# A change to a kernel

A Trainium2 kernel in raw Bass. Each change is traced through the code before it is run; then its result is given, and at the end why.

## The inputs

From the reference program:

~~~python
kernel_name = 'mk_seq_postln_d2_jaxref_r8_13f19a'
~~~

The reference program's inputs, by name, type and shape:

~~~text
L0_attn_x: float32 [4, 512, 128]
L0_attn_W_DQ: float32 [128, 32]
L0_attn_W_UQ: float32 [32, 128]
L0_attn_W_QR: float32 [32, 64]
L0_attn_W_DKV: float32 [128, 32]
L0_attn_W_UK: float32 [32, 128]
L0_attn_W_UV: float32 [32, 128]
L0_attn_W_KR: float32 [128, 4]
L0_attn_W_O: float32 [128, 128]
L0_ffn_router_w: float32 [128, 8]
L0_ffn_router_b: float32 [8]
L0_ffn_routed_w1: float32 [8, 128, 64]
L0_ffn_routed_w3: float32 [8, 128, 64]
L0_ffn_routed_w2: float32 [8, 64, 128]
L0_ffn_shared_w1: float32 [2, 128, 64]
L0_ffn_shared_w3: float32 [2, 128, 64]
L0_ffn_shared_w2: float32 [2, 64, 128]
L1_attn_Wr: float32 [1024, 128]
L1_attn_br: float32 [1024]
L1_attn_Wk: float32 [1024, 128]
L1_attn_bk: float32 [1024]
L1_attn_Wv: float32 [1024, 128]
L1_attn_bv: float32 [1024]
L1_attn_Wo: float32 [128, 1024]
L1_attn_bo: float32 [128]
L1_attn_time_decay: float32 [1024]
L1_attn_U: float32 [1024]
L1_ffn_gate_w: float32 [128, 8]
L1_ffn_W1: float32 [8, 128, 512]
L1_ffn_W2: float32 [8, 512, 128]
L1_ffn_W3: float32 [8, 128, 512]
L1_ffn_dom: float32 [8, 128]
~~~

## The kernel

This version passes the check below. Parts that the changes do not touch are left out, as marked.

~~~python
import math
from contextlib import ExitStack
import numpy as np
import concourse.bass as bass
from concourse import mybir
F32 = mybir.dt.float32
BF16 = mybir.dt.bfloat16
U32 = mybir.dt.uint32
I32 = mybir.dt.int32
ALU = mybir.AluOpType
ACT = mybir.ActivationFunctionType
B, S, D = 4, 512, 128
P = 128
TB = S // P
H, DH, DR, DL = 16, 8, 4, 32
DQK = DH + DR
# ... lines 17 to 33 left out
QK_SCALE = 1.0 / math.sqrt(DQK)
P_MIN, P_MAX = math.exp(-80.0 * QK_SCALE), math.exp(80.0 * QK_SCALE)
# ... lines 36 to 39 left out
def runs(order):
    out, at = [], 0
    while at < len(order):
        n = 1
        while at + n < len(order) and order[at + n] == order[at] + n:
            n += 1
        out.append((at, n))
# ... lines 47 to 55 stand in the diff
    def did(self, ins):
        ins.then_inc(self.sem, 1)
        self.n += 1
    def settle(self):
        self.eng.wait_ge(self.sem, self.first + self.n)
    def close(self):
        assert self.n == self.total, (self.n, self.total)
def network(nc, a, out):
    top = ExitStack()
    with top:
        def sb(name, shape, dt=F32, ctx=top):
            return ctx.enter_context(nc.sbuf_tensor(name, shape, dt))
        def sem(name):
            return top.enter_context(nc.semaphore(name))
        x_tok = sb("x_tok", [P, B * TB, D])
        x_feat = sb("x_feat", [P, B * S])
        x_pad = sb("x_pad", [P, B, S + 2])
        xn = sb("xn", [P, TB, D])
        x_sum = sb("x_sum", [P, TB, D])
# ... lines 75 to 80 left out
        ident = sb("ident", [P, P])
# ... lines 82 to 93 left out
        w_o = sb("w_o", [P, D])
# ... lines 95 to 98 left out
        w2_0 = sb("w2_0", [P, PAIRS, D])
        pair_sel = sb("pair_sel", [E8, RP, P])
        w_rwkv = {q: sb(f"w_{q}", [P, CH]) for q in "kvr"}
        w_out = sb("w_out", [P, CT, D])
        cols = sb("cols", [P, 5, CT])
        bo = sb("bo", [P, TB, D])
# ... lines 105 to 108 left out
        tail = top.enter_context(nc.psum_tensor("tail", [P, S], F32))
        pv = top.enter_context(nc.psum_tensor("pv", [P, S], F32))
        sc = [top.enter_context(nc.psum_tensor(f"sc{u}", [P, 3 * S], F32)) for u in range(2)]
        bank = [sc[k // 3][:, (k % 3) * S:(k % 3 + 1) * S] for k in range(6)]
        q_split = nc.dram_tensor("q_split", [B, 3, DQK * H, S], BF16).ap()
        k_split = nc.dram_tensor("k_split", [B, 3, DQK * H, S], BF16).ap()
        x_sorted = nc.dram_tensor("x_sorted", [SLOTS, D], F32).ap()
        y_sorted = nc.dram_tensor("y_sorted", [SLOTS, D], F32).ap()
# ... lines 117 to 120 left out
        stack_loaded = [sem(f"stack_loaded{u}") for u in range(2)]
        const_ready = sem("const_ready")
        v_const = sem("v_const")
        fold_mm, fold_ready = sem("fold_mm"), sem("fold_ready")
        qc_mm, kc_mm, rope_mm, v_mm = sem("qc_mm"), sem("kc_mm"), sem("rope_mm"), sem("v_mm")
        rope_ready, rot_ready = sem("rope_ready"), sem("rot_ready")
# ... lines 127 to 133 stand in the diff
        tail_read = {n: sem(f"tail_read{n}") for n in range(1, 5)}
        step = {n: sem(f"dve_step{n}") for n in range(1, 5)}
        var_ready = {n: sem(f"var_ready{n}") for n in range(1, 5)}
        rstd_ready = {n: sem(f"rstd_ready{n}") for n in range(1, 5)}
# ... lines 138 to 168 left out
        def residual_on_vector(dve, n, b, use):
            dve.wait_ge(tail_full[n], b * TAIL_USES[n] + use + 1)
            nc.vector.tensor_tensor(x_sum[:, :, :], tail[:, :].rearrange("p (t d) -> p t d", t=TB),
                                    x_tok[:, bass.ds(b * TB, TB), :], ALU.add).then_inc(tail_read[n], 1)
            dve.wait_ge(tail_read[n], b * TAIL_USES[n] + use + 1)
        def norm_on_vector(dve, n, b, steps):
            for t in range(TB):
                steps.did(nc.vector.bn_stats(stats[:, t, :], x_sum[:, t, :]))
            wait_apart(dve, steps.sem, steps.first + steps.n)
            for t in range(TB):
                steps.did(nc.vector.bn_aggr(mv[:, t, :], stats[:, t, :]))
            steps.settle()
            nc.vector.tensor_scalar(var_e[:, :], mv[:, :, 1], LN_EPS, None, ALU.add).then_inc(var_ready[n], 1)
            dve.wait_ge(rstd_ready[n], b + 1)
            if n < 4:
                dve.wait_ge(tail_full[n], b * TAIL_USES[n])
                dve.wait_ge(tok_stored[n], b)
            else:
                dve.wait_ge(out_stored, b * 16)
            for t in range(TB):
                ins = nc.vector.tensor_scalar(xn[:, t, :], x_sum[:, t, :], mv[:, t, 0:1], rstd[:, t:t + 1],
                                              ALU.subtract, ALU.mult)
                if t < TB - 1:
# ... lines 192 to 198 stand in the diff
            if n < 4:
                pool.wait_ge(xn_ready[n], b + 1)
                nc.gpsimd.tensor_copy(x_tok[:, bass.ds(b * TB, TB), :], xn[:, :, :]).then_inc(tok_stored[n], 1)
        def turn_norm_on_tensor(pe, n, b, use):
            pe.wait_ge(xn_ready[n], b + 1)
            pe.wait_ge(tail_read[n], b * TAIL_USES[n] + use)
            for t in range(TB):
                ins = pe.transpose(tail[:, t * P:(t + 1) * P], xn[:, t, :], ident[:, :])
            ins.then_inc(tail_full[n], 1)
        def router_on_tensor(pe, n, b, w):
            pe.wait_ge(cur_ready[n], b + 1)
            pe.wait_ge(tail_read[n], b * TAIL_USES[n])
            for t in range(TB):
                ins = pe.matmul(tail[:, t * E8:(t + 1) * E8], x_cur[:, t * P:(t + 1) * P], w[:, :],
                                start=True, stop=True)
            ins.then_inc(tail_full[n], 1)
        def router_on_vector(dve, n, b, steps, bias):
            dve.wait_ge(tail_full[n], b * TAIL_USES[n] + 1)
            src = tail[:, 0:TB * E8]
            dst = lg[:, :, :].rearrange("p t e -> p (t e)")
            if bias is None:
                nc.vector.tensor_copy(dst, src).then_inc(tail_read[n], 1)
            else:
                nc.vector.tensor_tensor(dst, src, bias, ALU.add).then_inc(tail_read[n], 1)
            wait_apart(dve, tail_read[n], b * TAIL_USES[n] + 1)
# ... lines 224 to 229 left out
            steps.settle()
            steps.did(nc.vector.tensor_copy(mif[:, :, :].rearrange("p k t -> p t k"), mi[:, :, 0:2]))
            steps.settle()
            io = iota8[:, :].rearrange("p (t e) -> p t e", t=TB)
            for k, oh in enumerate((oh1, oh2)):
                steps.did(nc.vector.tensor_tensor(
                    oh[:, :, :], io, mif[:, k, :].unsqueeze(2).to_broadcast([P, TB, E8]), ALU.is_equal))
            dve.wait_ge(tanh_ready[n], b + 1)
            steps.did(nc.vector.tensor_scalar(g1[:, :], tg[:, :], 0.5, 0.5, ALU.mult, ALU.add))
            steps.did(nc.vector.tensor_scalar(g2[:, :], tg[:, :], -0.5, 0.5, ALU.mult, ALU.add))
            steps.settle()
            for oh, g in ((oh1, g1), (oh2, g2)):
                steps.did(nc.vector.tensor_tensor(oh[:, :, :], oh[:, :, :],
                                                  g[:, :].unsqueeze(2).to_broadcast([P, TB, E8]), ALU.mult))
            steps.settle()
# ... lines 245 to 247 left out
        def router_on_scalar(act, n, b):
            act.wait_ge(diff_ready[n], b + 1)
            nc.scalar.activation(tg[:, :], mdiff[:, :], ACT.Tanh, scale=0.5).then_inc(tanh_ready[n], 1)
        with ExitStack() as one:
            wdq = sb("wdq", [DL, D], ctx=one)
            wdkv = sb("wdkv", [DL, D], ctx=one)
            wuq = sb("wuq", [DL, 2 * P], ctx=one)
            wukv = sb("wukv", [DL, 2 * P], ctx=one)
            f_q = sb("f_q", [P, P], ctx=one)
            f_k = sb("f_k", [P, P], ctx=one)
            f_v = sb("f_v", [P, P], ctx=one)
            f_ra = sb("f_ra", [P, P], ctx=one)
# ... lines 260 to 281 stand in the diff
                attn_loads = ((wdq[:, :], a["wdq"]), (wdkv[:, :], a["wdkv"]), (wuq[:, :], a["wuq"]),
                              (wukv[:, :], a["wukv"]), (f_ra[:, P // 2:], a["wkr_a"]), (f_rb[:, P // 2:], a["wkr_b"]))
                for dst, src in attn_loads:
                    sp.dma_start(dst, src).then_inc(ld_attn, 16)
                for b in range(B):
                    sp.dma_start(x_feat[:, b * S:(b + 1) * S], a["x_feat"][:, b * S:(b + 1) * S]).then_inc(ld_xf[b], 16)
# ... lines 288 to 294 stand in the diff
                for b in range(B):
                    u = b % 2
                    sp.wait_ge(part2_ready, 3 * b + 3)
                    sp.wait_ge(part1_ready, 3 * b + 3)
                    sp.wait_ge(part0_ready, 3 * b + 3)
                    c = DH * H
                    for dram, k, lo in ((q_split, 0, 0), (k_split, 1, P // 2)):
                        rows = dram[b].rearrange("s r c -> r s c")
                        sp.dma_start(rows[0:c], part[u][k][:, :, :]).then_inc(split_stored[b], 16)
                        sp.dma_start(rows[c:], part[u][2][lo:lo + P // 2, :, :]).then_inc(split_stored[b], 16)
                    sp.wait_ge(split_stored[b], 4 * 16)
                    if b >= 2:
                        sp.wait_ge(scores_ready, H * (b - 1))
                    for dst, dram, order in ((q_st[u], q_split, Q_PART), (k_st[u], k_split, K_PART)):
                        rows = dram[b].rearrange("s (k h) c -> (s k) h c", h=H)
                        for at, n in runs(order):
                            sp.dma_start(dst[at * DQK:(at + n) * DQK, :, :],
                                         rows[order[at] * DQK:(order[at] + n) * DQK]).then_inc(stack_loaded[u], 16)
                for dst, src in ((r0_w[:, :], a["r0_w"]), (r0_b[:, :], a["r0_b"]), (w1_0[:, :, :], a["w1_0"]),
                                 (w3_0[:, :, :], a["w3_0"]), (w2_0[:, :, :], a["w2_0"]), (pair_sel[:, :, :], a["pair_sel"])):
                    sp.dma_start(dst, src).then_inc(ld_ffn0, 16)
                for dst, src in ((w_rwkv["k"][:, :], a["wk"]), (w_rwkv["v"][:, :], a["wv"]), (w_rwkv["r"][:, :], a["wr"]),
                                 (w_out[:, :, :], a["w_out"]), (cols[:, :, :], a["cols"]), (bo[:, :, :], a["bo"]),
                                 (trem[:, :], a["trem"])):
                    sp.dma_start(dst, src).then_inc(ld_rwkv, 16)
                for dst, src in ((g_w[:, :], a["g_w"]), (dom[:, :], a["dom"])):
# ... lines 321 to 329 stand in the diff
                nc.gpsimd.memset(x_pad[:, :, S + 1:S + 2], 0.0).then_inc(const_ready, 1)
                for b in range(B):
                    u = b % 2
                    pool.wait_ge(rope_ready, 2 * b + 2)
# ... lines 334 to 337 left out
                        pool.wait_ge(part1_ready, 3 * b + k + 1)
                        nc.gpsimd.tensor_tensor(part[u][k][:, 2, :], res[k][:, :], part[u][k][:, 1, :], ALU.subtract)\
                            .then_inc(part2_ready, 1)
                pool.wait_ge(const_ready, 4)
# ... lines 342 to 353 stand in the diff
                pe.wait_ge(ld_attn, 8 * 16)
                pe.matmul(bank[0][:, 0:2 * P], wdq[:, :], wuq[:, :], start=True, stop=True).then_inc(fold_mm, 1)
                pe.matmul(bank[1][:, 0:2 * P], wdkv[:, :], wukv[:, :], start=True, stop=True).then_inc(fold_mm, 1)
                pe.wait_ge(fold_ready, 5)
                for b in range(B):
# ... lines 359 to 361 left out
                    pe.matmul(bank[0], f_q[:, :], x, start=True, stop=True).then_inc(qc_mm, 1)
                    pe.matmul(bank[1], f_k[:, :], x, start=True, stop=True).then_inc(kc_mm, 1)
                    pe.wait_ge(rope_ready, 2 * b)
                    pe.matmul(bank[2], f_ra[:, :], x, start=True, stop=True).then_inc(rope_mm, 1)
                    pe.matmul(bank[3], f_rb[:, :], x, start=True, stop=True).then_inc(rope_mm, 1)
                    pe.wait_ge(v_stored, b)
                    for t in range(TB):
                        ins = pe.matmul(bank[4][:, t * P:(t + 1) * P], x[:, t * P:(t + 1) * P], f_v[:, :],
                                        start=True, stop=True)
                    ins.then_inc(v_mm, 1)
                pe.wait_ge(part0_ready, 3 * B)
                pe.wait_ge(rope_ready, 2 * B)
# ... lines 374 to 427 stand in the diff
                half = P // 2
                for dst, src in ((f_q[:, :], bank[0][:, 0:P]), (f_ra[:, 0:half], bank[0][:, P:P + half]),
                                 (f_rb[:, 0:half], bank[0][:, P + half:2 * P]), (f_k[:, :], bank[1][:, 0:P]),
                                 (f_v[:, :], bank[1][:, P:2 * P])):
                    nc.scalar.copy(dst, src).then_inc(fold_ready, 1)
                for b in range(B):
                    u = b % 2
                    if b >= 2:
                        act.wait_ge(split_stored[b - 2], 4 * 16)
                    for k, ready, src in ((0, qc_mm, bank[0]), (1, kc_mm, bank[1]), (2, rot_ready, rot[:, :])):
# ... lines 438 to 467 stand in the diff
                    u = b % 2
                    dve.wait_ge(rot_ready, b)
                    dve.wait_ge(rope_mm, 2 * b + 1)
                    dve.wait_ge(ld_attn, 8 * 16)
                    nc.vector.tensor_tensor(ra[:, :], bank[2], cos[:, :], ALU.mult).then_inc(rope_ready, 1)
                    dve.wait_ge(rope_mm, 2 * b + 2)
                    nc.vector.tensor_tensor(rb[:, :], bank[3], sin[:, :], ALU.mult).then_inc(rope_ready, 1)
                    dve.wait_ge(part2_ready, 3 * b)
                    for k, src in enumerate((bank[0], bank[1], rot[:, :])):
                        dve.wait_ge(part0_ready, 3 * b + k + 1)
                        nc.vector.tensor_tensor(res[k][:, :], src, part[u][k][:, 0, :], ALU.subtract)\
# ... lines 479 to 515 stand in the diff
            hid = sb("hid", [P, PAIRS, S], ctx=two)
            g_t = sb("g_t", [E8, S], ctx=two)
            FFN0_STEPS = ROUTER_STEPS + NORM_STEPS
            h1, h3, gb = (bank[0], bank[1]), (bank[2], bank[3]), (bank[4], bank[5])
# ... lines 520 to 525 left out
            def _(pe):
                pe.wait_ge(ld_ffn0, 6 * 16)
                with pe.Fori(0, B) as b:
                    tails = b * TAIL_USES[2]
# ... lines 530 to 543 left out
                    pe.wait_ge(tail_read[2], tails + 1)
                    for t in range(TB):
                        ins = pe.transpose(tail[0:E8, t * P:(t + 1) * P], gates[:, t, :], ident[:, :])
                    ins.then_inc(tail_full[2], 1)
# ... lines 548 to 554 left out
                    for t in range(TB):
                        for m in range(PAIRS):
                            ins = pe.matmul(tail[:, t * P:(t + 1) * P], hid[:, m, t * P:(t + 1) * P], w2_0[:, m, :],
                                            start=(m == 0), stop=(m == PAIRS - 1))
                    ins.then_inc(tail_full[2], 1)
                    turn_norm_on_tensor(pe, 2, b, 3)
            @block.scalar
            def _(act):
                with act.Fori(0, B) as b:
                    tails = b * TAIL_USES[2]
                    act.wait_ge(h3_ready[2], b * PAIRS)
                    nc.scalar.copy(x_cur[:, :], x_feat[:, bass.ds(b * S, S)]).then_inc(cur_ready[2], 1)
                    for m in range(PAIRS):
# ... lines 568 to 572 left out
                        if m == 1:
                            act.wait_ge(tail_full[2], tails + 2)
                            act.wait_ge(gb_ready, b * RP)
                            nc.scalar.copy(g_t[:, :], tail[0:E8, :]).then_inc(gt_ready, 1)
                            act.wait_ge(gt_ready, b + 1)
                            nc.scalar.copy(tg[0:1, 0:1], tg[0:1, 0:1]).then_inc(tail_read[2], 1)
                    act.wait_ge(tail_full[2], tails + 4)
                    nc.scalar.copy(x_pad[:, bass.ds(b, 1), 1:S + 1], tail[:, :].unsqueeze(1)).then_inc(tail_read[2], 1)
            @block.vector
            def _(dve):
                dve.wait_ge(ld_ffn0, 6 * 16)
                with dve.Fori(0, B) as b:
                    steps = Steps(dve, step[2], b * FFN0_STEPS, FFN0_STEPS)
                    router_on_vector(dve, 2, b, steps, r0_b[:, :])
                    for m in range(PAIRS):
                        w = m % 2
                        dve.wait_ge(silu_ready[2], b * PAIRS + m + 1)
                        src = sil[w][:, :]
                        if m == 0:
                            dve.wait_ge(tail_full[2], b * TAIL_USES[2])
                        if m < RP:
                            dve.wait_ge(gb_ready, b * RP + m + 1)
                            nc.vector.tensor_tensor(sg[w][:, :], src, gb[w], ALU.mult).then_inc(gs_ready, 1)
                            dve.wait_ge(gs_ready, b * RP + m + 1)
                            src = sg[w][:, :]
                        dve.wait_ge(h3_ready[2], b * PAIRS + m + 1)
                        nc.vector.tensor_tensor(hid[:, m, :], src, h3[w], ALU.mult).then_inc(hid_ready[2], 1)
# ... lines 600 to 602 left out
        with ExitStack() as three:
# ... lines 604 to 609 left out
            ones = sb("ones", [P, S], ctx=three)
# ... lines 611 to 638 left out
            def _(pool):
                def tile(b, c):
                    w, n = c % 2, b * CT + c
                    pool.wait_ge(vb_ready, n + 1)
                    pool.wait_ge(e_ready, n + 1)
                    if not first(b, c, 2):
                        pool.wait_ge(num_ready, n - 1)
                    nc.gpsimd.tensor_tensor(euv[w][:, :], e_u[w], val[w][:, :], ALU.mult).then_inc(euv_ready, 1)
                    pool.wait_ge(sb_ready, n + 1)
                    if not first(b, c, CT):
                        pool.wait_ge(y_ready, n + 1 - CT)
                    nc.gpsimd.tensor_tensor(den[:, c % CT, :], sum_e[w][:, :], e_u[w], ALU.add).then_inc(den_ready, 1)
                    pool.wait_ge(sum_ev_ready, n + 1)
                    pool.wait_ge(euv_ready, n + 1)
                    if c % CT == 0 and not first(b, c, CT):
                        pool.wait_ge(half_out, b + 1)
                    if c % CT == HALF and not first(b, c, CT):
                        pool.wait_ge(tail_full[3], b * TAIL_USES[3])
                    nc.gpsimd.tensor_tensor(num[:, c % CT, :], sum_ev[w][:, :], euv[w][:, :], ALU.add).then_inc(num_ready, 1)
# ... lines 658 to 668 left out
            def _(pe):
                pe.wait_ge(ld_rwkv, 7 * 16)
                pe.wait_ge(wout_ready, 1)
                def project(b, c):
                    w, n = c % 2, b * CT + c
                    cs = slice(c % CT * P, (c % CT + 1) * P)
                    if not first(b, c, 2):
                        pe.wait_ge(karg_ready, n - 1)
                        pe.wait_ge(eu0_ready, n - 1)
                    if c % CT == 0:
                        pe.wait_ge(mixed, (b + c // CT) * 2 + 1)
                    pe.matmul(kb_[w], w_rwkv["k"][:, cs], mix["k"][:, :], start=True, stop=True).then_inc(k_ready, 1)
                    if not first(b, c, 2):
                        pe.wait_ge(vb_ready, n - 1)
                    if c % CT == 0:
                        pe.wait_ge(mixed, (b + c // CT) * 2 + 2)
                    pe.matmul(vb_[w], w_rwkv["v"][:, cs], mix["v"][:, :], start=True, stop=True).then_inc(v_ready, 1)
                    if not first(b, c, 2):
                        pe.wait_ge(th_ready, n - 1)
                    if c % CT == 0:
                        pe.wait_ge(mix_ready, b + c // CT + 1)
                    pe.matmul(rb_[w], w_rwkv["r"][:, cs], mix["r"][:, :], start=True, stop=True).then_inc(r_ready, 1)
                def output(b, c):
                    if c == 0:
                        pe.wait_ge(tail_read[3], b * TAIL_USES[3])
# ... lines 694 to 699 left out
                    if c == CT - 1:
                        ins.then_inc(tail_full[3], 1)
# ... lines 702 to 724 left out
            def _(act):
# ... lines 726 to 728 left out
                def tile(b, c):
                    w, n, cc = c % 2, b * CT + c, c % CT
                    act.wait_ge(karg_ready, n + 1)
                    if not first(b, c, 2):
                        act.wait_ge(sb_ready, n - 1)
                        act.wait_ge(ev_ready, n - 1)
                        act.wait_ge(den_ready, n - 1)
                    nc.scalar.activation(e_w[w], karg[w][:, :], ACT.Exp).then_inc(e0_ready, 1)
                    nc.scalar.activation(e_u[w], kb_[w], ACT.Exp, bias=ubk[:, cc:cc + 1]).then_inc(eu0_ready, 1)
                    act.wait_ge(v_ready, n + 1)
                    if not first(b, c, 2):
                        act.wait_ge(euv_ready, n - 1)
                    nc.scalar.activation(val[w][:, :], vb_[w], ACT.Identity, bias=col("bv", cc)).then_inc(vb_ready, 1)
                    act.wait_ge(r_ready, n + 1)
                    if not first(b, c, 2):
                        act.wait_ge(gated_ready, n - 1)
                    nc.scalar.activation(th[w][:, :], rb_[w], ACT.Tanh, bias=brh[:, cc:cc + 1], scale=0.5)\
                        .then_inc(th_ready, 1)
                def invert(b, k):
# ... lines 748 to 751 left out
                    nc.scalar.activation(den[:, hs, :], den[:, hs, :], ACT.Exp, scale=-1.0).then_inc(inv_ready, 1)
                def body(b, last):
# ... lines 754 to 761 left out
                    act.wait_ge(tail_full[3], b * TAIL_USES[3] + 2)
                    nc.scalar.copy(x_feat[:, bass.ds(b * S, S)], tail[:, :]).then_inc(tail_read[3], 1)
# ... lines 764 to 772 left out
            def _(dve):
                dve.wait_ge(ld_rwkv, 7 * 16)
                dve.wait_ge(const_ready, 4)
                nc.vector.memset(ones[:, :], 1.0).then_inc(setup, 1)
# ... lines 777 to 779 left out
                nc.vector.tensor_scalar(wneg[:, :], cols[:, COLS["td"], :], 0.0, -1.0, ALU.max, ALU.mult).then_inc(setup, 1)
                nc.vector.tensor_tensor(ubk[:, :], cols[:, COLS["u"], :], cols[:, COLS["bk"], :], ALU.add).then_inc(setup, 1)
                nc.vector.tensor_scalar(brh[:, :], cols[:, COLS["br"], :], 0.5, None, ALU.mult).then_inc(setup, 1)
# ... lines 783 to 787 left out
                def interpolate(b):
                    if not isinstance(b, int) or b:
                        dve.wait_ge(r_ready, b * CT)
                    for k, q in enumerate("kvr"):
                        eps = MIX[q]
                        nc.vector.tensor_scalar(mtmp[:, :], x_pad[:, bass.ds(b, 1), 2:S + 2].rearrange("p o s -> p (o s)"),
                                                1.0 - eps, None, ALU.mult).then_inc(after_scaled, 1)
# ... lines 795 to 808 left out
                def sums(b, c):
# ... lines 810 to 817 left out
                    nc.vector.tensor_tensor_scan(sum_e[w][:, 1:S], ones[:, 0:S - 1], e_w[w][:, 0:S - 1], 0.0,
                                                 ALU.mult, ALU.add).then_inc(sb_ready, 1)
# ... lines 820 to 822 left out
                    nc.vector.tensor_tensor(ev[w][:, :], e_w[w], val[w][:, :], ALU.mult).then_inc(ev_ready, 1)
# ... lines 824 to 828 left out
                    nc.vector.tensor_tensor_scan(sum_ev[w][:, 1:S], ones[:, 0:S - 1], ev[w][:, 0:S - 1], 0.0,
                                                 ALU.mult, ALU.add).then_inc(sum_ev_ready, 1)
# ... lines 831 to 836 left out
                def divide(b, c):
                    dve.wait_ge(gated_ready, b * CT + c + 1)
                    dve.wait_ge(inv_ready, b * 2 + c // HALF + 1)
                    nc.vector.tensor_tensor(num[:, c, :], num[:, c, :], den[:, c, :], ALU.mult).then_inc(y_ready, 1)
# ... lines 841 to 872 left out
        with ExitStack() as four:
# ... lines 874 to 923 left out
            def _(sp):
                for dst, src in ((before_tri, "before_tri"), (tile_no, "tile_no"), (thr, "thr")):
                    sp.dma_start(dst[:, :], a[src]).then_inc(ld_route, 16)
# ... lines 927 to 933 left out
                def load(s, w, wait):
                    if wait:
                        sp.wait_ge(xt_full, s - 1)
                    sp.dma_start(x_in[w][:, :], x_sorted[bass.ds(s * P, P), :]).then_inc(x_loaded[w], 16)
                def store(s, w):
                    sp.wait_ge(y_done, s + 1)
                    sp.dma_start(y_sorted[bass.ds(s * P, P), :], y_out[w][:, :]).then_inc(y_stored[w], 16)
# ... lines 941 to 955 left out
            def _(pool):
                pool.wait_ge(slot_ready, 1)
                pool.wait_ge(cleared, (SLOTS // P * D // ZW) * 16)
# ... lines 959 to 976 left out
            def _(pe):
# ... lines 978 to 985 left out
                pe.matmul(bank[0][:, 0:NT * E8], before_tri[:, :], picks, start=True, stop=True).then_inc(ranks_ready, 1)
                pe.matmul(bank[3][:, 0:NT * E8], one_row[:, :], picks, start=True, stop=True).then_inc(ranks_ready, 1)
# ... lines 988 to 993 left out
                def turn_in(s, half, w):
                    pe.wait_ge(x_loaded[w], (half + 1) * 16)
                    pe.wait_ge(xe_ready, s)
                    pe.transpose(tail[:, 0:P], x_in[w][:, :], ident[:, :]).then_inc(xt_full, 1)
# ... lines 998 to 1040 left out
            def _(act):
                act.wait_ge(diff_ready[4], 1)
                nc.scalar.activation(tgA[:, :], diffA[:, :], ACT.Tanh, scale=0.5).then_inc(tanh_ready[4], 1)
# ... lines 1044 to 1047 left out
                def copy_turned(s, w):
                    act.wait_ge(ht_full, s + 1)
                    act.wait_ge(down_ready[4], two_back(s))
                    nc.scalar.copy(hid_t[w][:, :], pv[:, :]).then_inc(ht_done, 1)
# ... lines 1052 to 1060 left out
            def _(dve):
                n = [0]
                def did(ins):
                    ins.then_inc(route_step, 1)
                    n[0] += 1
                def settle():
                    dve.wait_ge(route_step, n[0])
# ... lines 1068 to 1133 left out
                def shift_in(s, w):
                    e = dve.value_load(owner[0:1, bass.ds(s, 1)], min_val=0, max_val=E8 - 1)
                    dve.wait_ge(xt_full, s + 1)
                    dve.wait_ge(h3_ready[4], two_back(s))
                    nc.vector.tensor_scalar(xe[w][:, :], tail[:, 0:P], dom[:, bass.ds(e, 1)], None, ALU.add)\
                        .then_inc(xe_ready, 1)
                def hidden(s, w):
# ... lines 1141 to 1143 left out
                    nc.vector.tensor_tensor(hid[w][:, :], sil[w][:, :], h3[w], ALU.mult).then_inc(hid_ready[4], 1)
                def take_down(s, half, w):
                    dve.wait_ge(down_ready[4], s + 1)
                    dve.wait_ge(y_stored[w], half * 16)
                    nc.vector.tensor_copy(y_out[w][:, :], down[w][:, 0:D]).then_inc(y_done, 1)
# ... lines 1149 to 1165 left out
                for b in range(B):
                    steps = Steps(dve, step[4], b * COMBINE_STEPS, COMBINE_STEPS)
# ... lines 1168 to 1170 left out
                    for t in range(TB):
                        n_t = b * TB + t
                        steps.did(nc.vector.scalar_tensor_tensor(x_sum[:, t, :], y_got[0][:, n_t, :], gate[:, 0, n_t:n_t + 1],
                                                                 x_tok[:, n_t, :], ALU.mult, ALU.add))
                    steps.settle()
                    for t in range(TB):
                        n_t = b * TB + t
                        nc.vector.scalar_tensor_tensor(x_sum[:, t, :], y_got[1][:, n_t, :], gate[:, 1, n_t:n_t + 1],
                                                       x_sum[:, t, :], ALU.mult, ALU.add).then_inc(acc_ready, 1)
                    dve.wait_ge(acc_ready, (b + 1) * TB)
                    norm_on_vector(dve, 4, b, steps)
                    steps.close()
def _constants():
    inv = np.float32(THETA) ** (-np.arange(0, DR, 2, dtype=np.float32) / np.float32(DR))
    ang = np.arange(S, dtype=np.float32)[:, None] * inv.astype(np.float32)
# ... lines 1186 to 1197 stand in the diff
        "thr": np.tile(np.arange(B * TB, dtype=np.float32) * P, (P, 1)),
        "iota_nt": np.tile(np.arange(E8, dtype=np.float32), (P, B * TB, 1)),
        "trem": np.tile(np.float32(S) - np.arange(1, S + 1, dtype=np.float32), (P, 1)),
    }
def _lay_out(i):
    x = i["L0_attn_x"].reshape(B * S, D)
    swap = np.arange(DR) ^ 1
    qr = i["L0_attn_W_QR"].reshape(DL, H, DR)
    kr = i["L0_attn_W_KR"]
    def feature_major(w, width):
        return w.reshape(w.shape[0], H, width).transpose(0, 2, 1).reshape(w.shape[0], H * width)
    def pairs_up(routed, shared):
        w = np.concatenate([routed, shared])
        return w.transpose(1, 0, 2).reshape(D, PAIRS, P)
    w2 = np.concatenate([i["L0_ffn_routed_w2"], i["L0_ffn_shared_w2"]])
    return {
        "x_tok": x, "x_feat": x.T,
        "wdq": i["L0_attn_W_DQ"].T, "wdkv": i["L0_attn_W_DKV"].T,
        "wuq": np.concatenate([feature_major(i["L0_attn_W_UQ"], DH), feature_major(i["L0_attn_W_QR"], DR),
                               feature_major(qr[:, :, swap].reshape(DL, H * DR), DR)], axis=1),
        "wukv": np.concatenate([feature_major(i["L0_attn_W_UK"], DH), i["L0_attn_W_UV"]], axis=1),
        "wkr_a": np.repeat(kr, H, axis=1), "wkr_b": np.repeat(kr[:, swap], H, axis=1),
        "w_o": i["L0_attn_W_O"],
        "r0_w": i["L0_ffn_router_w"], "r0_b": np.tile(i["L0_ffn_router_b"], (P, TB)),
        "w1_0": pairs_up(i["L0_ffn_routed_w1"], i["L0_ffn_shared_w1"]),
        "w3_0": pairs_up(i["L0_ffn_routed_w3"], i["L0_ffn_shared_w3"]),
        "w2_0": w2.reshape(PAIRS, P, D).transpose(1, 0, 2),
        "wk": i["L1_attn_Wk"].T, "wv": i["L1_attn_Wv"].T, "wr": i["L1_attn_Wr"].T,
        "w_out": i["L1_attn_Wo"].T.reshape(CT, P, D).transpose(1, 0, 2),
        "cols": np.stack([i[n].reshape(CT, P).T for n in
                          ("L1_attn_bk", "L1_attn_bv", "L1_attn_br", "L1_attn_time_decay", "L1_attn_U")], axis=1),
        "bo": np.tile(i["L1_attn_bo"], (P, TB, 1)),
# ... lines 1230 to 1232 left out
def kernel(**inputs):
    import concourse.bacc as bacc
    from concourse.bass_utils import run_bass_kernel_spmd as run
    arrays = _lay_out({k: np.asarray(v) for k, v in inputs.items()})
# ... lines 1237 to 1239 left out
    for name, value in arrays.items():
        value = np.ascontiguousarray(value)
        feed["in_" + name] = value
        aps[name] = nc.dram_tensor("in_" + name, value.shape, mybir.dt.from_np(value.dtype), kind="ExternalInput").ap()
    out = nc.dram_tensor("out", (B, S, D), F32, kind="ExternalOutput").ap()
    network(nc, aps, out)
    return run(nc, [feed], core_ids=[0]).results[0]["out"]
~~~

## The check

Each version is built for the chip and then run in the instruction-level simulator with its race detector on. The run must end, and the outputs must be finite and agree with the reference within bounds. A version can fail by a data race, a semaphore race, a deadlock, NaN or inf, wrong values, a read of memory that it has not written, or a refusal by the build. The simulator fills memory that was never written with NaN and refuses most reads of bytes that still belong to an earlier tile.

## Change 1, to the kernel above

~~~diff
--- before.py
+++ after.py
@@ -47,9 +47,10 @@
         at += n
     return out
 STACK_DMAS = len(runs(Q_PART)) + len(runs(K_PART))
-KB_AT = (0, 512, 1024, 896)
-KB_LEN = tuple(S - P * kb for kb in range(TB))
-SC = 1280
+LATER_AT = (S, 2 * S, 2 * S - P)
+def score_block(k, q):
+    return k * P if q == k else LATER_AT[k] + (q - k - 1) * P
+SC = TB * (TB + 1) // 2 * P
 class Steps:
     def __init__(self, eng, sem, first, total):
         self.eng, self.sem, self.first, self.total, self.n = eng, sem, first, total, 0
@@ -127,7 +128,6 @@
         part0_ready, res_ready = sem("part0_ready"), sem("res_ready")
         part1_ready, part2_ready = sem("part1_ready"), sem("part2_ready")
         v_stored = sem("v_stored")
-        v_cur_ready = sem("v_cur_ready")
         scores_ready, exp_ready, probs_ready, pv_ready = (sem(n) for n in ("scores_ready", "exp_ready", "probs_ready", "pv_ready"))
         pv_read = sem("pv_read")
         tail_full = {n: sem(f"tail_full{n}") for n in range(1, 5)}
@@ -192,7 +192,7 @@
                     steps.did(ins)
             ins.then_inc(xn_ready[n], 1)
         NORM_STEPS = 2 * TB + (TB - 1)
-        TAIL_USES = {1: TB + 3, 2: 4, 3: 2, 4: 1}
+        TAIL_USES = {1: 3, 2: 4, 3: 2, 4: 1}
         def norm_on_pool(pool, n, b):
             pool.wait_ge(var_ready[n], b + 1)
             nc.gpsimd.tensor_tensor(rstd[:, :], var_e[:, :], m_half[:, :], ALU.pow).then_inc(rstd_ready[n], 1)
@@ -260,22 +260,22 @@
             f_rb = sb("f_rb", [P, P], ctx=one)
             cos = sb("cos", [P, S], ctx=one)
             sin = sb("sin", [P, S], ctx=one)
-            tri = sb("tri", [P, 2 * P], ctx=one)
+            upper = sb("upper", [P, S], ctx=one)
             ra = sb("ra", [P, S], ctx=one)
             rb = sb("rb", [P, S], ctx=one)
             rot = sb("rot", [P, S], ctx=one)
             res = [sb(f"res{k}", [P, S], ctx=one) for k in range(3)]
             part = [[sb(f"part{u}{k}", [P, 3, S], BF16, ctx=one) for k in range(3)] for u in range(2)]
-            v_all = sb("v_all", [P, B * TB, D], ctx=one)
-            v_cur = sb("v_cur", [P, TB, H, 32], ctx=one)
+            v_one = sb("v_one", [P, B * TB, H, DH + 1], ctx=one)
             q_st = [sb(f"q_st{u}", [STACK, H, S], BF16, ctx=one) for u in range(2)]
             k_st = [sb(f"k_st{u}", [STACK, H, S], BF16, ctx=one) for u in range(2)]
-            probs = [sb(f"probs{u}", [P, SC], ctx=one) for u in range(2)]
-            o_feat = sb("o_feat", [P, S], ctx=one)
+            probs = [sb(f"probs{u}", [P, SC], ctx=one) for u in range(4)]
             rden = sb("rden", [P, TB, 4], ctx=one)
             o_tok = sb("o_tok", [P, TB, D], ctx=one)
             o_t = sb("o_t", [P, S], ctx=one)
-            ATT_STEPS = 2 * H + 4 + NORM_STEPS
+            ATT_STEPS = H // 4 + NORM_STEPS
+            HH = 2 * H
+            TURN_OUT, PROJECT, RESIDUAL, TURN_NORM = H + 5, H + 6, H + 7, H + 11
             block = one.enter_context(nc.Block())
             @block.sync
             def _(sp):
@@ -288,7 +288,7 @@
                     if b == 0:
                         sp.dma_start(cos[:, :], a["cos"]).then_inc(ld_attn, 16)
                         sp.dma_start(sin[:, :], a["sin"]).then_inc(ld_attn, 16)
-                for dst, src in ((w_o[:, :], a["w_o"]), (ident[:, :], a["ident"]), (tri[:, :], a["tri"]),
+                for dst, src in ((w_o[:, :], a["w_o"]), (ident[:, :], a["ident"]), (upper[:, :], a["upper"]),
                                  (iota8[:, :], a["iota8"])):
                     sp.dma_start(dst, src).then_inc(ld_x, 16)
                 sp.dma_start(x_tok[:, :, :], a["x_tok"].rearrange("(n p) d -> p n d", p=P)).then_inc(ld_x, 16)
@@ -321,9 +321,7 @@
                     sp.dma_start(dst, src).then_inc(ld_gate, 16)
             @block.gpsimd
             def _(pool):
-                nc.gpsimd.memset(v_cur[:, :, :, :], 0.0).then_inc(v_const, 1)
-                pool.wait_ge(v_const, 1)
-                nc.gpsimd.memset(v_cur[:, :, :, DH:DH + 1], 1.0).then_inc(v_const, 1)
+                nc.gpsimd.memset(v_one[:, :, :, DH:DH + 1], 1.0).then_inc(v_const, 1)
                 nc.gpsimd.memset(m_half[:, :], -0.5).then_inc(const_ready, 1)
                 nc.gpsimd.memset(zeros[:, :], 0.0).then_inc(const_ready, 1)
                 nc.gpsimd.memset(x_pad[:, :, 0:1], 0.0).then_inc(const_ready, 1)
@@ -342,12 +340,6 @@
                 with pool.Fori(0, B // 2) as pair:
                     for u in range(2):
                         b = pair * 2 + u
-                        pool.wait_ge(v_stored, B)
-                        pool.wait_ge(v_const, 2)
-                        pool.wait_ge(pv_ready, b * H)
-                        nc.gpsimd.tensor_copy(v_cur[:, :, :, 0:DH],
-                                              v_all[:, bass.ds(b * TB, TB), :].rearrange("p t (h d) -> p t h d", h=H))\
-                            .then_inc(v_cur_ready, 1)
                         norm_on_pool(pool, 1, b)
             @block.tensor
             def _(pe):
@@ -374,54 +366,60 @@
                 pe.wait_ge(res_ready, 3 * B)
                 pe.wait_ge(v_stored, B)
                 pe.wait_ge(ld_x, 5 * 16)
+                pe.wait_ge(v_const, 1)
                 with pe.Fori(0, B // 2) as pair:
-                    for u in range(2):
+                    def scores(m):
+                        u, h = m // H, m % H
+                        if h == 0:
+                            pe.wait_ge(stack_loaded[u], (pair + 1) * (16 * STACK_DMAS))
+                        pe.wait_ge(exp_ready, pair * HH + max(m - 1, 0))
+                        for k in range(TB):
+                            for lo, hi in ((k, k + 1), (k + 1, TB)):
+                                if lo < hi:
+                                    at = score_block(k, lo)
+                                    ins = pe.matmul(sc[m % 2][:, at:at + (hi - lo) * P], k_st[u][:, h, k * P:(k + 1) * P],
+                                                    q_st[u][:, h, lo * P:hi * P], start=True, stop=True)
+                        ins.then_inc(scores_ready, 1)
+                    def values(m):
+                        h, g, j = m % H, m // 4, m % 4
+                        pe.wait_ge(probs_ready, pair * (2 * HH) + 2 * (m + 1))
+                        if j == 0:
+                            pe.wait_ge(pv_read, pair * (HH // 4) + max(g - 1, 0))
+                        for t in range(TB):
+                            at = ((g % 2 * TB + t) * 4 + j) * (DH + 1)
+                            for k in range(t + 1):
+                                block_at = score_block(k, t)
+                                v = v_one[:, bass.ds(pair * (2 * TB) + (m // H * TB + k), 1), h, :]
+                                ins = pe.matmul(pv[:, at:at + DH + 1], probs[j][:, block_at:block_at + P],
+                                                v.rearrange("p o c -> p (o c)"), start=(k == 0), stop=(k == t))
+                        ins.then_inc(pv_ready, 1)
+                    def turn_out(u):
                         b = pair * 2 + u
-                        tails = b * TAIL_USES[1]
-                        def scores(h):
-                            w = h % 2
-                            pe.wait_ge(exp_ready, b * H + max(h - 1, 0))
-                            for kb in range(TB):
-                                ins = pe.matmul(sc[w][:, KB_AT[kb]:KB_AT[kb] + KB_LEN[kb]],
-                                                k_st[u][:, h, kb * P:(kb + 1) * P], q_st[u][:, h, kb * P:S],
-                                                start=True, stop=True)
-                            ins.then_inc(scores_ready, 1)
-                        def values(h):
-                            j = h % 4
-                            pe.wait_ge(probs_ready, b * H + h + 1)
-                            if j == 0:
-                                pe.wait_ge(pv_read, b * 4 + h // 4)
-                            for kb in range(TB):
-                                ins = pe.matmul(pv[32 * j:32 * j + 32, kb * P:S], v_cur[:, kb, h, :],
-                                                probs[h % 2][:, KB_AT[kb]:KB_AT[kb] + KB_LEN[kb]],
-                                                start=(kb == 0), stop=(kb == TB - 1))
-                            ins.then_inc(pv_ready, 1)
-                        def turn_group(g):
-                            pe.wait_ge(pv_read, b * 4 + g + 1)
-                            pe.wait_ge(tail_read[1], tails + g)
-                            for t in range(TB):
-                                ins = pe.transpose(tail[:, t * P:(t + 1) * P], o_feat[:, t * P:(t + 1) * P], ident[:, :])
-                            ins.then_inc(tail_full[1], 1)
-                        pe.wait_ge(stack_loaded[u], (pair + 1) * (16 * STACK_DMAS))
-                        pe.wait_ge(v_cur_ready, b + 1)
-                        scores(0)
-                        for h in range(1, H + 1):
-                            if h < H:
-                                scores(h)
-                            if h > 4 and h % 4 == 1:
-                                turn_group(h // 4 - 1)
-                            values(h - 1)
-                        turn_group(3)
-                        pe.wait_ge(tail_read[1], tails + 4)
+                        pe.wait_ge(pv_read, (b + 1) * (H // 4))
+                        pe.wait_ge(tail_read[1], b * TAIL_USES[1])
                         for t in range(TB):
                             ins = pe.transpose(tail[:, t * P:(t + 1) * P], o_tok[:, t, :], ident[:, :])
                         ins.then_inc(tail_full[1], 1)
-                        pe.wait_ge(tail_read[1], tails + 5)
+                    def project(u):
+                        pe.wait_ge(tail_read[1], (pair * 2 + u) * TAIL_USES[1] + 1)
                         for t in range(TB):
                             ins = pe.matmul(tail[:, t * P:(t + 1) * P], o_t[:, t * P:(t + 1) * P], w_o[:, :],
                                             start=True, stop=True)
                         ins.then_inc(tail_full[1], 1)
-                        turn_norm_on_tensor(pe, 1, b, 6)
+                    for m in range(HH + 2):
+                        if m < HH:
+                            scores(m)
+                        if m == TURN_OUT:
+                            turn_out(0)
+                        if m == PROJECT:
+                            project(0)
+                        if m == TURN_NORM:
+                            turn_norm_on_tensor(pe, 1, pair * 2, 2)
+                        if m >= 2:
+                            values(m - 2)
+                    turn_out(1)
+                    project(1)
+                    turn_norm_on_tensor(pe, 1, pair * 2 + 1, 2)
             @block.scalar
             def _(act):
                 act.wait_ge(fold_mm, 2)
@@ -438,30 +436,30 @@
                         act.wait_ge(ready, b + 1)
                         nc.scalar.copy(part[u][k][:, 0, :], src).then_inc(part0_ready, 1)
                     act.wait_ge(v_mm, b + 1)
-                    nc.scalar.copy(v_all[:, b * TB:(b + 1) * TB, :], bank[4].rearrange("p (t d) -> p t d", t=TB))\
+                    nc.scalar.copy(v_one[:, b * TB:(b + 1) * TB, :, 0:DH], bank[4].rearrange("p (t h d) -> p t h d", t=TB, h=H))\
                         .then_inc(v_stored, 1)
                     for k in range(3):
                         act.wait_ge(res_ready, 3 * b + k + 1)
                         nc.scalar.copy(part[u][k][:, 1, :], res[k][:, :]).then_inc(part1_ready, 1)
                 with act.Fori(0, B // 2) as pair:
-                    for u in range(2):
+                    def keep_turned(u):
+                        act.wait_ge(tail_full[1], (pair * 2 + u) * TAIL_USES[1] + 1)
+                        nc.scalar.copy(o_t[:, :], tail[:, :]).then_inc(tail_read[1], 1)
+                    def keep_features(u):
                         b = pair * 2 + u
-                        tails = b * TAIL_USES[1]
-                        for h in range(H + 1):
-                            if h < H:
-                                act.wait_ge(scores_ready, b * H + h + 1)
-                                act.wait_ge(pv_ready, b * H + max(h - 1, 0))
-                                nc.scalar.activation(probs[h % 2][:, :], sc[h % 2][:, 0:SC], ACT.Exp, scale=QK_SCALE)\
-                                    .then_inc(exp_ready, 1)
-                            if h > 0 and h % 4 == 0:
-                                g = h // 4 - 1
-                                act.wait_ge(pv_ready, b * H + h)
-                                act.wait_ge(tail_full[1], tails + g)
-                                nc.scalar.copy(o_feat[:, :], pv[:, :]).then_inc(pv_read, 1)
-                        act.wait_ge(tail_full[1], tails + 5)
-                        nc.scalar.copy(o_t[:, :], tail[:, :]).then_inc(tail_read[1], 1)
-                        act.wait_ge(tail_full[1], tails + 7)
+                        act.wait_ge(tail_full[1], b * TAIL_USES[1] + 3)
                         nc.scalar.copy(x_feat[:, bass.ds(b * S, S)], tail[:, :]).then_inc(tail_read[1], 1)
+                    for m in range(HH):
+                        act.wait_ge(scores_ready, pair * HH + (m + 1))
+                        act.wait_ge(pv_ready, pair * HH + max(m - 3, 0))
+                        nc.scalar.activation(probs[m % 4][:, :], sc[m % 2][:, 0:SC], ACT.Exp, scale=QK_SCALE)\
+                            .then_inc(exp_ready, 1)
+                        if m == TURN_OUT:
+                            keep_turned(0)
+                        if m == TURN_NORM:
+                            keep_features(0)
+                    keep_turned(1)
+                    keep_features(1)
             @block.vector
             def _(dve):
                 for b in range(B):
@@ -479,37 +477,38 @@
                             .then_inc(res_ready, 1)
                 dve.wait_ge(ld_x, 5 * 16)
                 with dve.Fori(0, B // 2) as pair:
-                    for u in range(2):
-                        b = pair * 2 + u
-                        tails = b * TAIL_USES[1]
-                        steps = Steps(dve, step[1], b * ATT_STEPS, ATT_STEPS)
-                        def clip_and_mask(h):
-                            p = probs[h % 2]
-                            dve.wait_ge(exp_ready, b * H + h + 1)
-                            steps.did(nc.vector.tensor_scalar(p[:, :], p[:, :], P_MIN, P_MAX, ALU.max, ALU.min))
-                            steps.settle()
-                            diag = p[:, 0:2 * S].rearrange("p (k c) -> p k c", c=S)[:, :, 0:P]
-                            steps.did(nc.vector.tensor_tensor(
-                                diag, diag, tri[:, :].rearrange("p (k c) -> p k c", c=P), ALU.mult))
-                            pair_23 = p[:, KB_AT[3]:KB_AT[2] + P]
-                            nc.vector.tensor_tensor(pair_23, pair_23, tri[:, :], ALU.mult).then_inc(probs_ready, 1)
-                        def normalise(g):
-                            dve.wait_ge(tail_full[1], tails + g + 1)
-                            t4 = tail[:, :].rearrange("p (t j c) -> p t j c", t=TB, j=4)
-                            steps.did(nc.vector.reciprocal(rden[:, :, :], t4[:, :, :, DH]))
-                            steps.settle()
-                            ov = o_tok[:, :, :].rearrange("p t (h d) -> p t h d", d=DH)[:, :, 4 * g:4 * g + 4, :]
-                            nc.vector.tensor_tensor(ov, t4[:, :, :, 0:DH],
-                                                    rden[:, :, :].unsqueeze(3).to_broadcast([P, TB, 4, DH]), ALU.mult)\
-                                .then_inc(tail_read[1], 1)
-                        for h in range(H):
-                            clip_and_mask(h)
-                            if h >= 6 and h % 4 == 2:
-                                normalise(h // 4 - 1)
-                        normalise(3)
-                        residual_on_vector(dve, 1, b, 5)
-                        norm_on_vector(dve, 1, b, steps)
-                        steps.close()
+                    steps = [Steps(dve, step[1], (pair * 2 + u) * ATT_STEPS, ATT_STEPS) for u in range(2)]
+                    def clip_and_mask(m):
+                        p = probs[m % 4]
+                        dve.wait_ge(exp_ready, pair * HH + (m + 1))
+                        nc.vector.tensor_scalar(p[:, S:SC], p[:, S:SC], P_MIN, P_MAX, ALU.max, ALU.min).then_inc(probs_ready, 1)
+                        nc.vector.scalar_tensor_tensor(p[:, 0:S], p[:, 0:S], P_MIN, upper[:, :], ALU.max, ALU.min)\
+                            .then_inc(probs_ready, 1)
+                    def normalise(g):
+                        u, gh = g // (H // 4), g % (H // 4)
+                        dve.wait_ge(pv_ready, pair * HH + 4 * (g + 1))
+                        width = TB * 4 * (DH + 1)
+                        t4 = pv[:, g % 2 * width:(g % 2 + 1) * width].rearrange("p (t j c) -> p t j c", t=TB, j=4)
+                        steps[u].did(nc.vector.reciprocal(rden[:, :, :], t4[:, :, :, DH]))
+                        steps[u].settle()
+                        if gh == 0:
+                            dve.wait_ge(tail_full[1], pair * (2 * TAIL_USES[1]) + u)
+                        ov = o_tok[:, :, :].rearrange("p t (h d) -> p t h d", d=DH)[:, :, 4 * gh:4 * gh + 4, :]
+                        nc.vector.tensor_tensor(ov, t4[:, :, :, 0:DH],
+                                                rden[:, :, :].unsqueeze(3).to_broadcast([P, TB, 4, DH]), ALU.mult)\
+                            .then_inc(pv_read, 1)
+                    def add_and_norm(u):
+                        residual_on_vector(dve, 1, pair * 2 + u, 1)
+                        norm_on_vector(dve, 1, pair * 2 + u, steps[u])
+                        steps[u].close()
+                    for m in range(HH):
+                        clip_and_mask(m)
+                        if m >= 6 and m % 4 == 2:
+                            normalise(m // 4 - 1)
+                        if m == RESIDUAL:
+                            add_and_norm(0)
+                    normalise(HH // 4 - 1)
+                    add_and_norm(1)
         with ExitStack() as two:
             sil = [sb(f"sil{u}", [P, S], ctx=two) for u in range(2)]
             sg = [sb(f"sg{u}", [P, S], ctx=two) for u in range(2)]
@@ -1186,12 +1185,12 @@
     row = np.arange(P) // H % DR
     cos = np.cos(ang).astype(np.float32).T[row // 2]
     sin = np.sin(ang).astype(np.float32).T[row // 2] * np.where(row % 2 == 0, -1, 1).astype(np.float32)[:, None]
-    tri = np.triu(np.ones((P, P), np.float32))
+    upper = np.triu(np.full((P, P), P_MAX, np.float32))
     pair_sel = np.zeros((E8, RP, P), np.float32)
     for e in range(E8):
         pair_sel[e, e // 2, HID0 * (e % 2):HID0 * (e % 2 + 1)] = 1
     return {
-        "cos": cos, "sin": sin, "ident": np.eye(P, dtype=np.float32), "tri": np.tile(tri, (1, 2)),
+        "cos": cos, "sin": sin, "ident": np.eye(P, dtype=np.float32), "upper": np.tile(upper, (1, TB)),
         "iota8": np.tile(np.arange(E8, dtype=np.float32), (P, TB)), "pair_sel": pair_sel,
         "before_tri": np.triu(np.ones((P, P), np.float32), 1),
         "tile_no": np.tile(np.arange(TILES, dtype=np.float32), (P, 1)),
~~~

### Trace

**Step 1. The hunks in order.**
- Constants: KB_AT and KB_LEN are replaced by `LATER_AT`, `score_block` and a new `SC`. The column layout of `sc` and `probs` changes.
- Semaphores: `v_cur_ready` is dropped.
- `TAIL_USES[1]` goes from 7 to 3.
- Buffers: `tri` becomes `upper` [P,S], and `v_all` and `v_cur` become `v_one` [P,16,16,9]. `probs` goes from 2 to 4 buffers and `o_feat` is removed. `ATT_STEPS = H // 4 + NORM_STEPS`. The names `HH`, `TURN_OUT`, `PROJECT`, `RESIDUAL`, `TURN_NORM` are new.
- Sync: loads `upper` instead of `tri`.
- Pool: one memset of the ones column; the copy into `v_cur` and its waits go.
- Tensor: one loop over 32 heads per pair. `values` now puts tokens on partitions of the `pv` bank, in two column halves.
- Scalar: copies V into `v_one`; exp uses `probs[m % 4]`; the copy of `pv` goes.
- Vector: clip and mask become two independent operations, `normalise` reads `pv`, and two `Steps` objects exist at once on `step[1]`.
- Constants: `upper` holds P_MAX on and above the diagonal, otherwise 0.

**Step 2. Score layout.** SC = 4·5/2·128 = 1280.
- Diagonal blocks take columns 0–511, which is bank 0.
- For k=0 the later blocks start at 512 and take 384 columns, to 896.
- For k=2 the later block is at 896, to 1024.
- For k=1 they start at 1024 and take 256, to 1280.

No block overlaps another and no matmul crosses a 512-column bank. For k=3 the second range is (4, 4), so `if lo < hi` skips it before `LATER_AT[3]` could be indexed. Exp reads `0:SC`, all of it written.

**Step 3. Masking.** `max(p, P_MIN)` then `min(…, upper)` gives 0 below the diagonal and the clipped value elsewhere. A stored score block has keys on partitions and queries on columns, so `triu` keeps key ≤ query. The two operations write disjoint ranges, `S:SC` and `0:S`, and each increments `probs_ready`. PE waits for `2 * (m + 1)`, and with 64 increments per pair the base `pair * (2 * HH)` agrees.

**Step 4. V operand.** `v_one` columns 0:DH are written by the scalar copies, and PE waits `v_stored, B`. Column DH is written by the Pool memset, and PE waits `v_const, 1`. Every byte read is written first.

**Step 5. Reuse of `probs` and `sc`.** Exp(m) overwrites `probs[m % 4]`, last read by values(m−4), and waits `pv_ready ≥ max(m-3, 0)`, which covers values 0 to m−4. Scores(m) waits `exp_ready ≥ m-1`, so exp(m−2) has finished with that `sc`. Both hold for m=0, 16 and 31.

**Step 6. The `pv` bank.** A group occupies 4·4·9 = 144 columns; two halves take 288 of 512, all in one bank. Each accumulation finishes before the next start flag, so cleared bits hurt no open sum.

Can PE write while Vector reads? For g=1, PE waits only `pv_read ≥ max(g-1,0)` = 0. values(4) and values(5) therefore need only probabilities 4 and 5. Vector reaches normalise(0) at m=6, waiting only for `pv_ready ≥ 4`. Nothing orders values(5) against the reads of group 0. The columns differ but the bank and quadrants are the same; the Trainium skill's PSUM page says that such a pair collides even at disjoint columns. This is a real exposure, dependent on timing.

**Step 7. The `tail` chain for u=0.** The indices are TURN_OUT=21, PROJECT=22, RESIDUAL=23, TURN_NORM=27.
- turn_out(0) at PE m=21 needs `pv_read ≥ 4`, from normalise(3) at Vector m=18.
- keep_turned(0) gives `tail_read` 1, and project(0) gives `tail_full` 2.
- The residual waits for use 1, that is `tail_full ≥ 2`, and gives `tail_read` 2.
- The final turn uses index 2, and `keep_features` waits for 3.

Three fills and three reads match `TAIL_USES[1]`.

**Step 8. The two `Steps` objects.** ATT_STEPS = 16/4 + (8+3) = 15. For pair 0, `steps[0].first` = 0 and `steps[1].first` = 15, both on `step[1]`. `settle` waits for `self.first + self.n`. That presumes that all 15 increments of batch 0 precede the first settle of batch 1. Does the program order on Vector give that?

Normalise is called at m=6, 10, 14, 18, 22, 26, 30 with g = 0, 1, 2, 3, 4, 5, 6. Groups 0–3 have u=0, so after m=18 the semaphore is 4, with settles at 1, 2, 3 and 4 all met.

At m=22, g = 22//4 − 1 = 4, so u = 4//4 = 1. `steps[1].did(...)` raises the semaphore from 4 to 5 and sets steps[1].n = 1. `steps[u].settle()` then waits for 15 + 1 = 16.

The missing 11 increments are the 4 bn_stats, 4 bn_aggr and 3 xn operations of batch 0. They come from `add_and_norm(0)` under `if m == RESIDUAL`, at m=23, later on the same Vector queue. No printed line on another engine increments `step[1]`. The wait for 16 cannot be met at value 5.

**Step 9. Effect on the others.** Vector never issues clip_and_mask(23). PE stops at values(23), which needs `probs_ready ≥ 48` against 46 reached. Scalar then stops at exp(27), which needs `pv_ready ≥ 24`. Pool waits for `var_ready[1]`. Nothing breaks the chain; every schedule reaches it in the first pair. `close` does not expose it at trace time, since each object's own total is 15.

**Step 10. Remaining places.** For `o_tok` reuse, normalise(4) waits `tail_full ≥ 1`, so turn_out(0) has read it. `xn` keeps its waits in `norm_on_vector`, and `x_tok` its wait on `xn_ready` in `norm_on_pool`.

**Step 11. Weighing.** Two faults stand: the shared `pv` bank, which can collide from m=6 depending on timing, and the wait for 16 at Vector m=22, which no schedule can satisfy. The certain fault ranks first, so the forecast is a hang in the first attention pair; a reported bank conflict is the runner-up.

Verdict before the run: it deadlocks (chance of passing: 3 in 100).

### Result

The version failed with a data race.

~~~text
PsumBankConflict: PSUM bank conflict (core 0): DVE READ(pv) and the earlier PE WRITE(pv) both use PSUM bank 1, partitions 0-31, and nothing orders them: the earlier instruction is PE instruction #133 and engine DVE is only synchronized with PE instructions through #123.
Prior Instruction I-565 :  PE Matmult out=[dt.float32@pv_set+252:[[512, 128], [1, 9]]] in=[dt.float32@v_one_set:R[PE_tmp_563][[2304, 128], [1, 9]], dt.float32@probs0_set+384:[[1280, 128], [1, 128]]] start_tensor_calc=False stop_tensor_calc=True tile_size=(128, 128) tile_position=(0, 0)  update:S[pv_ready]++1
Current Instruction I-2257 : DVE Reciprocal wait:S[pv_ready]>=R[DVE_tmp_2236] out=[dt.float32@rden_set:[[16, 128], [1, 16]]] in=[dt.float32@pv_set+8:[[512, 128], [9, 16]]]  update:S[dve_step1]++1
~~~

## Trying a fix

Step 6 found it: PE #133 is the last matmul of values(4), offset 252, against normalise(0) reading from offset 8. No bank is spare, so group g must wait for g reads. Step 8's unreachable settle is still behind it; one pair-long count cures that.

~~~diff
--- before.py
+++ after.py
@@ -385,5 +385,5 @@
                         pe.wait_ge(probs_ready, pair * (2 * HH) + 2 * (m + 1))
                         if j == 0:
-                            pe.wait_ge(pv_read, pair * (HH // 4) + max(g - 1, 0))
+                            pe.wait_ge(pv_read, pair * (HH // 4) + g)
                         for t in range(TB):
                             at = ((g % 2 * TB + t) * 4 + j) * (DH + 1)
@@ -478,5 +478,5 @@
                 dve.wait_ge(ld_x, 5 * 16)
                 with dve.Fori(0, B // 2) as pair:
-                    steps = [Steps(dve, step[1], (pair * 2 + u) * ATT_STEPS, ATT_STEPS) for u in range(2)]
+                    steps = Steps(dve, step[1], pair * (2 * ATT_STEPS), 2 * ATT_STEPS)
                     def clip_and_mask(m):
                         p = probs[m % 4]
@@ -490,6 +490,6 @@
                         width = TB * 4 * (DH + 1)
                         t4 = pv[:, g % 2 * width:(g % 2 + 1) * width].rearrange("p (t j c) -> p t j c", t=TB, j=4)
-                        steps[u].did(nc.vector.reciprocal(rden[:, :, :], t4[:, :, :, DH]))
-                        steps[u].settle()
+                        steps.did(nc.vector.reciprocal(rden[:, :, :], t4[:, :, :, DH]))
+                        steps.settle()
                         if gh == 0:
                             dve.wait_ge(tail_full[1], pair * (2 * TAIL_USES[1]) + u)
@@ -500,6 +500,5 @@
                     def add_and_norm(u):
                         residual_on_vector(dve, 1, pair * 2 + u, 1)
-                        norm_on_vector(dve, 1, pair * 2 + u, steps[u])
-                        steps[u].close()
+                        norm_on_vector(dve, 1, pair * 2 + u, steps)
                     for m in range(HH):
                         clip_and_mask(m)
@@ -510,4 +509,5 @@
                     normalise(HH // 4 - 1)
                     add_and_norm(1)
+                    steps.close()
         with ExitStack() as two:
             sil = [sb(f"sil{u}", [P, S], ctx=two) for u in range(2)]
~~~

PE now starts group g only after normalise(g-1), and scores(4g+2) are issued before that wait, so Vector can reach the normalise. The new wait closes no cycle. The shared count follows Vector's program order: 8 reciprocals plus 22 norm steps make 30, twice ATT_STEPS, so close holds. The remaining risk is a fault in the later part of the loop, which the conflict hid; the printed waits on tail, o_tok and probs make that unlikely. Chance of passing: 87 in 100.

The patched version passed the check.

The run confirms that the two edits together pass; neither was run alone, the hang of step 8 was never observed, and the patched version was not run on a chip. The patch cures the fault: `+ g` supplies the missing order. It gives up the overlap of group g's value matmuls with Vector's reads of group g-1, so the `g % 2` halves in `values` and `normalise` no longer buy any and could be dropped.

## Why change 1 failed

The deciding rule is on the Trainium skill's PSUM page: two engines collide per bank and quadrant, even at disjoint columns. Before the change, `pe.wait_ge(pv_read, b * 4 + h // 4)` asked for every earlier group's read before a new group began. A chip whose accesses overlapped in time would raise `PSUM_COLLISION` and mostly return wrong data to the reader (not run).

The trace in hindsight. Step 6 found the right bank and wait, but step 11 ranked it wrongly: "can collide from `m=6` depending on timing" was set below "the wait for 16 at Vector m=22". The detector asks whether anything orders the pair, so the missing order is reported on reaching m=6, well before m=22.

Step 8 holds by its arithmetic: 15+1=16 against 5 increments, a hang not run because the race stops the run first.

Step 9 misplaces Scalar. PE blocks in `values(23)` at its m=25, after `scores(25)`, so `scores_ready` stays at 26 and exp(26), which needs 27, stops, not exp(27).

To carry over. When a change drops or relaxes a wait between two engines that access one PSUM bank, check bank and quadrant, not columns; rank such an unordered pair by where the detector first meets it, ahead of a later certain hang.
